# A change to a kernel

A Trainium2 kernel in Tile for eight cores. Each change is traced through the code before it is run; then its result is given, and at the end why.

## The inputs

From the reference program:

~~~python
kernel_name = 'mk_conv_attn_hybrid_d2_conv_nchw512_r2_44bffa'
~~~

The reference program's inputs, by name, type and shape, before any split over the cores:

~~~text
x: bfloat16 [4, 256, 32, 32]
L0_conv_wq: bfloat16 [32, 256]
L0_conv_wk: bfloat16 [32, 256]
L0_conv_wv: bfloat16 [256, 256]
L0_conv_gamma: bfloat16 [1]
L1_attn_gn_scale: bfloat16 [256]
L1_attn_gn_bias: bfloat16 [256]
L1_attn_w_qkv: bfloat16 [256, 768]
L1_attn_b_qkv: bfloat16 [768]
L1_attn_w_proj: bfloat16 [256, 256]
L1_attn_b_proj: bfloat16 [256]
L1_ffn_Wr: bfloat16 [256, 8]
L1_ffn_br: bfloat16 [8]
L1_ffn_W1: bfloat16 [8, 256, 1024]
L1_ffn_b1: bfloat16 [8, 1024]
L1_ffn_W2: bfloat16 [8, 1024, 256]
L1_ffn_b2: bfloat16 [8, 256]
~~~

## The kernel

This version passes the check below.

~~~python
import numpy as np
from contextlib import ExitStack
from concourse import mybir, bass
from concourse.libnrt import PhysicalAddress, get_dma_mask_from_physical, logical_to_physical_core_id
from concourse.kernels.custom_comms.operand import DstId, remote_transfer
F32 = mybir.dt.float32
BF = mybir.dt.bfloat16
I32 = mybir.dt.int32
I16 = mybir.dt.int16
A = mybir.ActivationFunctionType
ALU = mybir.AluOpType
AX = mybir.AxisListType
PSUM = bass.MemoryType.PSUM
ET = mybir.EngineType
NG = 2
TG = 256
CAP = 64
NS = 8 * CAP
SAFE = 80.0
def input_shard_spec():
    return {"x": (("core_a", "core_b"), None, None, None)}
def bc(ap, axis, n):
    u = ap.unsqueeze(axis)
    shp = list(u.shape)
    shp[axis] = n
    return u.to_broadcast(shp)
def phys_of(arm, logical):
    return logical_to_physical_core_id(logical, arm.node_id_4, trn_type="TRN2")
def send(arm, dst_phys, remote_sem, src, dst, one=False):
    pa = PhysicalAddress.from_phys(dst_phys)
    mask = get_dma_mask_from_physical(arm.pa.phys, dst_phys)
    return remote_transfer(
        dst_ids=[DstId(rid=pa.rid, pnc=pa.pnc)],
        dma_engine_mask=mask & -mask if one else mask,
        remote_sem=remote_sem.sem, src=src, dst=dst)
def n_engines(src_phys, dst_phys):
    return bin(get_dma_mask_from_physical(src_phys, dst_phys)).count("1")
def kernel(tc, ins, outs):
    nc = tc.nc
    ins = {k: v[tuple(slice(None) for _ in v.shape)] for k, v in ins.items()}
    pid = nc.sync.partition_id()
    half = pid % 2
    GROUP = [list(range(8))]
    with ExitStack() as es:
        cp = es.enter_context(tc.tile_pool(name="const", bufs=1))
        wk = es.enter_context(tc.tile_pool(name="work", bufs=2))
        pp = es.enter_context(tc.tile_pool(name="pbuf", bufs=4))
        l0cm = tc.tile_pool(name="l0", bufs=1)
        lp = l0cm.__enter__()
        psS = es.enter_context(tc.tile_pool(name="psS", bufs=2, space=PSUM))
        psA = es.enter_context(tc.tile_pool(name="psA", bufs=2, space=PSUM))
        psG = es.enter_context(tc.tile_pool(name="psG", bufs=2, space=PSUM))
        es.enter_context(tc.manual_schedule(engines={ET.PE, ET.Activation, ET.DVE, ET.SP}))
        def S():
            return psS.tile([128, 2, 512], F32, name="S", tag="S")
        def ACC():
            return psA.tile([128, 512], F32, name="acc", tag="acc")
        def GEN(shape, dt=F32):
            return psG.tile(shape, dt, name="gen", tag="gen")
        cols = [0.0]
        def mm(out, lhsT, rhs, **kw):
            n = 1
            for d in rhs.shape[1:]:
                n *= d
            cols[0] += n * rhs.shape[0] / 128
            nc.tensor.matmul(out, lhsT, rhs, **kw)
        nc.scalar.preload_act_table_set("natural_log_exp_and_others")
        wqk_sb = cp.tile([64, 256], BF, name="wqk_sb")
        nc.scalar.dma_start(out=wqk_sb[0:32], in_=ins["L0_conv_wq"])
        nc.scalar.dma_start(out=wqk_sb[32:64], in_=ins["L0_conv_wk"])
        x_sb = lp.tile([128, 2, 1024], BF, name="x_sb")
        xs = ins["x"][0].rearrange("(t p) h w -> p t (h w)", p=128)
        nc.sync.dma_start(out=x_sb[:, :, 0:512], in_=xs[:, :, bass.ds(half * 512, 512)])
        nc.sync.dma_start(out=x_sb[:, :, 512:1024], in_=xs[:, :, bass.ds(512 - half * 512, 512)])
        wv_sb = cp.tile([128, 2, 256], BF, name="wv_sb")
        nc.sync.dma_start(out=wv_sb[:], in_=ins["L0_conv_wv"].rearrange("(t p) c -> p t c", p=128))
        gam = cp.tile([128, 1], BF, name="gam")
        nc.scalar.dma_start(out=gam[:], in_=ins["L0_conv_gamma"].unsqueeze(0).to_broadcast([128, 1]))
        wqkv_sb = lp.tile([128, 2, 768], BF, name="wqkv_sb")
        nc.sync.dma_start(out=wqkv_sb[:], in_=ins["L1_attn_w_qkv"].rearrange("(t p) c -> p t c", p=128))
        gns = cp.tile([128, 2], BF, name="gns")
        gnb = cp.tile([128, 2], BF, name="gnb")
        nc.sync.dma_start(out=gns[:], in_=ins["L1_attn_gn_scale"].rearrange("(t p) -> p t", p=128))
        nc.sync.dma_start(out=gnb[:], in_=ins["L1_attn_gn_bias"].rearrange("(t p) -> p t", p=128))
        bq_sb = cp.tile([1, 768], BF, name="bq_sb")
        nc.sync.dma_start(out=bq_sb[:], in_=ins["L1_attn_b_qkv"].unsqueeze(0))
        wp_sb = cp.tile([128, 2, 256], BF, name="wp_sb")
        nc.sync.dma_start(out=wp_sb[:], in_=ins["L1_attn_w_proj"].rearrange("(t p) c -> p t c", p=128))
        bp_sb = cp.tile([1, 256], BF, name="bp_sb")
        nc.sync.dma_start(out=bp_sb[:], in_=ins["L1_attn_b_proj"].unsqueeze(0))
        br_sb = cp.tile([1, 8], BF, name="br_sb")
        nc.sync.dma_start(out=br_sb[:], in_=ins["L1_ffn_br"].unsqueeze(0))
        wr_sb = cp.tile([128, 2, 8], BF, name="wr_sb")
        nc.sync.dma_start(out=wr_sb[:], in_=ins["L1_ffn_Wr"].rearrange("(t p) c -> p t c", p=128))
        b1_sb = cp.tile([8, 1024], BF, name="b1_sb")
        nc.sync.dma_start(out=b1_sb[:], in_=ins["L1_ffn_b1"])
        b2bc = cp.tile([128, 4, 256], BF, name="b2bc")
        for r in range(2):
            nc.sync.dma_start(out=b2bc[64 * r:64 * r + 64], in_=ins["L1_ffn_b2"].rearrange("(p r) c -> r p c", r=2)[r].unsqueeze(0).to_broadcast([64, 4, 256]))
        W1 = [cp.tile([128, 2, 1024], BF, name=f"w1_{e}") for e in range(8)]
        W2 = [cp.tile([128, 8, 256], BF, name=f"w2_{e}") for e in range(8)]
        def load_w1(e):
            nc.sync.dma_start(out=W1[e][:], in_=ins["L1_ffn_W1"][e].rearrange("(t p) h -> p t h", p=128))
        def load_w2(e):
            nc.sync.dma_start(out=W2[e][:], in_=ins["L1_ffn_W2"][e].rearrange("(t p) c -> p t c", p=128))
        NEARLY = 5
        for e in range(NEARLY):
            load_w1(e)
        jmp = cp.tile([128, 128], F32, name="jmp")
        nc.gpsimd.iota(jmp[:], pattern=[[1, 128]], base=0, channel_multiplier=-1, allow_small_or_imprecise_dtypes=True)
        warm = cp.tile([128, 512], BF, name="warm")
        nc.vector.memset(warm[:], 0.0)
        onesb = cp.tile([128, 128], BF, name="onesb")
        nc.vector.memset(onesb[:], 1.0)
        quart = cp.tile([128, 1], BF, name="quart")
        nc.vector.memset(quart[:], 0.125)
        eps5 = cp.tile([128, 1], F32, name="eps5")
        nc.vector.memset(eps5[:], 1e-5)
        identb = cp.tile([128, 128], BF, name="identb")
        nc.vector.tensor_scalar(identb[:], jmp[:], 0.0, None, op0=ALU.is_equal)
        identf = cp.tile([128, 128], F32, name="identf")
        nc.vector.tensor_scalar(identf[:], jmp[:], 0.0, None, op0=ALU.is_equal)
        v0 = lp.tile([128, 8, 257], BF, name="v0")
        nc.gpsimd.memset(v0[:, :, 256:257], 1.0)
        mhalf = cp.tile([128, 2], F32, name="mhalf")
        nc.gpsimd.memset(mhalf[:], -0.5)
        jg = cp.tile([128, 16, 8], I32, name="jg")
        nc.gpsimd.iota(jg[:], pattern=[[8, 16], [0, 8]], base=0, channel_multiplier=-1)
        jgf = cp.tile([128, 128], F32, name="jgf")
        nc.gpsimd.tensor_copy(jgf[:], jg[:].rearrange("p a b -> p (a b)"))
        U = cp.tile([128, 128], BF, name="U")
        nc.gpsimd.tensor_scalar(U[:], jmp[:], 0.0, None, op0=ALU.is_gt)
        v1 = cp.tile([128, 8, 8, 33], BF, name="v1")
        nc.gpsimd.memset(v1[:, :, :, 32:33], 1.0)
        g1 = cp.tile([128, 128], F32, name="g1")
        nc.gpsimd.tensor_scalar(g1[:], jgf[:], 0.0, 1.0 / 8192, op0=ALU.is_le, op1=ALU.mult)
        g2 = cp.tile([128, 128], F32, name="g2")
        nc.gpsimd.tensor_scalar(g2[:], jgf[:], -8.0, None, op0=ALU.is_gt)
        Gm = cp.tile([128, 128], F32, name="Gm")
        nc.gpsimd.tensor_tensor(Gm[:], g1[:], g2[:], op=ALU.mult)
        hm2 = cp.tile([128, 2], F32, name="hm2")
        nc.gpsimd.memset(hm2[:], 0.0)
        for q4 in range(4):
            nc.gpsimd.memset(hm2[32 * q4:32 * q4 + 32, q4 % 2:q4 % 2 + 1], 1.0)
        gnsf = cp.tile([128, 2], F32, name="gnsf")
        nc.gpsimd.tensor_copy(gnsf[:], gns[:])
        wru = lp.tile([128, 2, 3, 256], BF, name="wru")
        for k in range(2):
            nc.gpsimd.tensor_copy(wru[:, k].rearrange("p t (h d) -> p t h d", h=8), wqkv_sb[:, k].rearrange("p (h t d) -> p t h d", h=8, t=3))
        bq3 = cp.tile([1, 3, 256], BF, name="bq3")
        nc.gpsimd.tensor_copy(bq3[:].rearrange("p t (h d) -> p t h d", h=8), bq_sb[:].rearrange("p (h t d) -> p t h d", h=8, t=3))
        iot = cp.tile([128, NS], I16, name="iot")
        nc.gpsimd.iota(iot[:], pattern=[[1, NS]], base=1, channel_multiplier=0)
        eid = cp.tile([128, 8], F32, name="eid")
        nc.gpsimd.iota(eid[:], pattern=[[1, 8]], base=0, channel_multiplier=0, allow_small_or_imprecise_dtypes=True)
        off2 = cp.tile([128, 2, 8], F32, name="off2")
        nc.gpsimd.iota(off2[:], pattern=[[0, 2], [CAP, 8]], base=1, channel_multiplier=0, allow_small_or_imprecise_dtypes=True)
        pw = S()
        def dummy(n, i=0, w=512):
            for _ in range(n):
                mm(pw[:, i, 0:w], warm[:, 0:128], warm[:, 0:w], start=True, stop=True, skip_group_check=True)
        dummy(5)
        pt = GEN([128, 2, 64], BF)
        for k in range(2):
            nc.tensor.transpose(pt[:, k], wqk_sb[:, k * 128:(k + 1) * 128], identb[0:64, 0:64])
        wqT = cp.tile([128, 2, 4, 32], BF, name="wqT")
        wkT = cp.tile([128, 2, 4, 32], BF, name="wkT")
        nc.vector.tensor_copy(wkT[:], bc(pt[:, :, 32:64], 2, 4))
        nc.vector.tensor_copy(wqT[:], bc(pt[:, :, 0:32], 2, 4))
        dummy(2)
        qT0 = lp.tile([128, 1024], BF, name="qT0")
        kT0 = lp.tile([128, 512], BF, name="kT0")
        gk0 = ACC()
        for k in range(2):
            mm(gk0[:], wkT[:, k].rearrange("p a b -> p (a b)"), x_sb[:, k, 0:512], start=(k == 0), stop=(k == 1))
        gq0 = ACC()
        for k in range(2):
            mm(gq0[:], wqT[:, k].rearrange("p a b -> p (a b)"), x_sb[:, k, 0:512], start=(k == 0), stop=(k == 1))
        nc.scalar.copy(kT0[:], gk0[:])
        for h in range(2):
            nc.vector.tensor_copy(qT0[:, h * 256:(h + 1) * 256], gq0[:, h * 256:(h + 1) * 256])
        pt2 = GEN([128, 2, 256], BF)
        for k in range(2):
            for o in range(2):
                nc.tensor.transpose(pt2[:, k, o * 128:(o + 1) * 128], wv_sb[:, o, k * 128:(k + 1) * 128], identb[:])
        wvT = cp.tile([128, 2, 256], BF, name="wvT")
        nc.scalar.copy(wvT[:], pt2[:])
        gq1 = GEN([128, 512])
        for k in range(2):
            mm(gq1[:], wqT[:, k].rearrange("p a b -> p (a b)"), x_sb[:, k, 512:1024], start=(k == 0), stop=(k == 1))
        gamf = cp.tile([128, 1], F32, name="gamf")
        nc.vector.tensor_copy(gamf[:], gam[:])
        nc.vector.tensor_copy(qT0[:, 512:1024], gq1[:])
        def l0_scores(ip):
            s = S()
            for r in range(2):
                ib = 2 * ip + r
                rg = 32 * (ib % 4)
                mm(s[:, r], qT0[rg:rg + 32, ib * 128:(ib + 1) * 128], kT0[rg:rg + 32, :], start=True, stop=True)
            return s
        def l0_v(ip):
            g = GEN([128, 2, 256])
            for r in range(2):
                ib = 2 * ip + r
                for k in range(2):
                    mm(g[:, r], x_sb[:, k, ib * 128:(ib + 1) * 128], wvT[:, k], start=(k == 0), stop=(k == 1))
            nc.vector.tensor_scalar(v0[:, 2 * ip:2 * ip + 2, 0:256], g[:], gamf[:], None, op0=ALU.mult)
        P0 = [pp.tile([128, 2, 512], BF, name="P", tag="P") for _ in range(4)]
        os_ = [ACC(), ACC()]
        def l0_exp(ip, s):
            nc.scalar.activation(P0[ip][:], s[:], A.Exp)
        def l0_pv(jb, ip):
            for r in range(2):
                ib = 2 * ip + r
                mm(os_[jb][:, 0:257], P0[ip][:, r, jb * 128:(jb + 1) * 128], v0[:, ib], start=(ib == 0), stop=(ib == 7))
        s0 = l0_scores(0)
        l0_exp(0, s0)
        l0_v(0)
        s1 = l0_scores(1)
        l0_exp(1, s1)
        l0_v(1)
        s2 = l0_scores(2)
        l0_exp(2, s2)
        l0_pv(0, 0)
        l0_pv(1, 0)
        l0_v(2)
        s3 = l0_scores(3)
        l0_exp(3, s3)
        l0_pv(0, 1)
        l0_pv(1, 1)
        l0_v(3)
        l0_pv(0, 2)
        l0_pv(1, 2)
        xT = lp.tile([128, 4, 256], BF, name="xT")
        g = GEN([128, 4, 256], BF)
        for r in range(4):
            for k in range(2):
                nc.tensor.transpose(g[:, r, k * 128:(k + 1) * 128], x_sb[:, k, r * 128:(r + 1) * 128], identb[:])
        nc.scalar.copy(xT[:], g[:])
        l0_pv(0, 3)
        l0_pv(1, 3)
        os_ += [GEN([128, 512]), GEN([128, 512])]
        for jb in (2, 3):
            for ip in range(4):
                l0_pv(jb, ip)
        t0 = lp.tile([128, 4, 256], F32, name="t0")
        t1b = lp.tile([128, 4, 256], BF, name="t1b")
        sqt = lp.tile([128, 4, 256], BF, name="sqt")
        base = cp.tile([128, 4, 256], F32, name="base")
        junk = lp.tile([128, 256], BF, name="junk")
        sm, ss, den, deni, mean, msq, var, rl, rs, nm2, r1 = ([lp.tile([128, 2], F32, name=f"{n}{i}") for i in range(2)] for n in (
            "sm", "ss", "den", "deni", "mean", "msq", "var", "rl", "rs", "nm2", "r1"))
        def den_of(jb):
            i, c = jb // 2, slice(jb % 2, jb % 2 + 1)
            nc.vector.tensor_scalar(den[i][:, c], os_[jb][:, 256:257], 1e-30, None, op0=ALU.max)
        def rec_of(jb):
            i, c = jb // 2, slice(jb % 2, jb % 2 + 1)
            nc.vector.reciprocal(deni[i][:, c], den[i][:, c])
        def t0_of(jb):
            i, c = jb // 2, slice(jb % 2, jb % 2 + 1)
            nc.vector.scalar_tensor_tensor(t0[:, jb], os_[jb][:, 0:256], deni[i][:, c], xT[:, jb], op0=ALU.mult, op1=ALU.add, accum_out=sm[i][:, c])
        def sq_of(jb):
            i, c = jb // 2, slice(jb % 2, jb % 2 + 1)
            nc.scalar.activation(junk[:], t0[:, jb], A.Square, accum_out=ss[i][:, c])
        def mean_of(i):
            nc.vector.tensor_scalar(mean[i][:], sm[i][:], 1.0 / 256, None, op0=ALU.mult)
        def msq_of(i):
            nc.vector.tensor_tensor(msq[i][:], mean[i][:], mean[i][:], op=ALU.mult)
        def var_of(i):
            nc.vector.scalar_tensor_tensor(var[i][:], ss[i][:], 1.0 / 256, msq[i][:], op0=ALU.mult, op1=ALU.subtract)
        def rs_of(i):
            nc.scalar.activation(rl[i][:], var[i][:], A.Ln, bias=eps5[:])
            nc.scalar.activation(rs[i][:], rl[i][:], A.Exp, scale=-0.5)
        def t1_of(jb):
            i, c = jb // 2, slice(jb % 2, jb % 2 + 1)
            nc.vector.tensor_scalar(t1b[:, jb], t0[:, jb], mean[i][:, c], rs[i][:, c], op0=ALU.subtract, op1=ALU.mult)
        def sqt_of(jb):
            nc.vector.tensor_tensor(sqt[:, jb], t1b[:, jb], t1b[:, jb], op=ALU.mult)
        pw = S()
        cst = S()
        pm = cst[:, 0, 0:16]
        pb = cst[:, 0, 16:22]
        pwr = cst[:, 0, 32:48].rearrange("p (k e) -> p k e", k=2)
        for k in range(2):
            mm(pm[:, 0:8], onesb[:], wr_sb[:, k], start=(k == 0), stop=(k == 1), skip_group_check=True)
        mm(pm[:, 8:16], onesb[0:1, :], br_sb[:], start=True, stop=True, skip_group_check=True)
        dummy(2)
        for g in range(2):
            for t in range(3):
                c = 3 * g + t
                for k in range(2):
                    mm(pb[:, c:c + 1], wru[:, k, t, g * 128:(g + 1) * 128], gnb[:, k:k + 1], start=(k == 0), stop=False, skip_group_check=True)
                mm(pb[:, c:c + 1], bq3[0:1, t, g * 128:(g + 1) * 128], onesb[0:1, 0:1], start=False, stop=True, skip_group_check=True)
        dummy(3)
        den_of(0)
        den_of(1)
        rec_of(0)
        rec_of(1)
        t0_of(0)
        sq_of(0)
        t0_of(1)
        sq_of(1)
        den_of(2)
        mean_of(0)
        rec_of(2)
        msq_of(0)
        t0_of(2)
        sq_of(2)
        var_of(0)
        rs_of(0)
        den_of(3)
        rec_of(3)
        t0_of(3)
        sq_of(3)
        t1_of(0)
        mean_of(1)
        t1_of(1)
        msq_of(1)
        var_of(1)
        rs_of(1)
        sqt_of(0)
        sqt_of(1)
        t1_of(2)
        t1_of(3)
        nc.scalar.activation(sqt[:, 2], t1b[:, 2], A.Square)
        sqt_of(3)
        hTo = cp.tile([128, 1024], BF, name="hTo")
        hTp = cp.tile([128, 1024], BF, name="hTp")
        sto = cp.tile([128, 4], F32, name="sto")
        stp = cp.tile([128, 4], F32, name="stp")
        pst = ACC()
        gT_ = [GEN([128, 512], BF), GEN([128, 512], BF)]
        def stat_mm(i, src, jb, first):
            for k in range(2):
                c = 2 * k + i
                mm(pst[:, c:c + 1], src[:, jb, k * 128:(k + 1) * 128], onesb[:, 0:1], start=(first and k == 0), stop=(jb == 3), skip_group_check=True)
        for jb in range(4):
            for k in range(2):
                nc.tensor.transpose(gT_[k][:, jb * 128:(jb + 1) * 128], t1b[:, jb, k * 128:(k + 1) * 128], identb[:])
            stat_mm(0, t1b, jb, jb == 0)
            if jb == 1:
                dummy(2)
        for jb in range(4):
            stat_mm(1, sqt, jb, False)
        nc.vector.tensor_copy(sto[:], pst[:, 0:4])
        nc.scalar.copy(hTo[:, 0:512], gT_[0][:])
        nc.vector.tensor_copy(hTo[:, 512:1024], gT_[1][:])
        with tc.collective(replica_groups=GROUP, shared_outs=[hTp[:], stp[:]], sems=2) as cc:
            for arm in tc.SwitchCoreId([ET.Pool], n=512):
                peer = phys_of(arm, arm.logical ^ 1)
                cc.remote_dma_fused([send(arm, peer, cc.sems[0], sto[:], stp[:], one=True)])
                cc.remote_dma_fused([send(arm, peer, cc.sems[1], hTo[:], hTp[:])])
            cc.wait_inc(cc.sems[0], 1, acquire=[stp[:]])
            cc.wait_inc(cc.sems[1], 16, acquire=[hTp[:]])
        gate = cp.tile([128, 4], F32, name="gate")
        nc.sync.dma_start(out=gate[:], in_=stp[:])
        dummy(2)
        pbc = GEN([128, 256])
        gw = GEN([128, 2, 256], BF)
        for k in range(2):
            for c in range(2):
                nc.tensor.transpose(gw[:, c, k * 128:(k + 1) * 128], wp_sb[:, k, c * 128:(c + 1) * 128], identb[:])
        dummy(4)
        bqk = cp.tile([128, 6], F32, name="bqk")
        nc.vector.tensor_copy(bqk[:], pb)
        cm = cp.tile([128, 8], F32, name="cm")
        nc.vector.tensor_scalar(cm[:], pm[:, 0:8], 1.0 / 256, None, op0=ALU.mult)
        brb = cp.tile([128, 8], F32, name="brb")
        nc.vector.tensor_copy(brb[:], pm[:, 8:16])
        wpT = lp.tile([128, 2, 256], BF, name="wpT")
        nc.scalar.copy(wpT[:], gw[:])
        wrf = cp.tile([128, 2, 8], F32, name="wrf")
        nc.vector.tensor_copy(wrf[:], wr_sb[:])
        wrc = cp.tile([128, 2, 8], F32, name="wrc")
        nc.vector.tensor_tensor(wrc[:], wrf[:], bc(cm[:], 1, 2), op=ALU.subtract)
        vbc = cp.tile([128, 2], BF, name="vbc")
        nc.vector.tensor_copy(vbc[:], bqk[:].rearrange("p (g t) -> p g t", t=3)[:, :, 2])
        wr2 = cp.tile([128, 2, 2, 8], BF, name="wr2")
        nc.vector.tensor_copy(wr2[:, 0], wrc[:])
        nc.vector.tensor_tensor(wr2[:, 1], wrc[:], wr2[:, 0], op=ALU.subtract)
        mm(pbc[:], onesb[0:1, :], bp_sb[:], start=True, stop=False)
        for k in range(2):
            mm(pbc[:], vbc[:, k:k + 1].to_broadcast([128, 128]), wp_sb[:, k], start=False, stop=(k == 1))
        prow = cp.tile([128, 256], F32, name="prow")
        nc.scalar.copy(prow[:], pbc[:])
        wr3 = cp.tile([128, 2, 3, 256], BF, name="wr3")
        nc.vector.tensor_scalar(wr3[:, 0], wru[:, 0], gnsf[:, 0:1], None, op0=ALU.mult)
        nc.scalar.activation(wr3[:, 1], wru[:, 1], A.Copy, scale=gnsf[:, 1:2])
        bqm = cp.tile([128, 1], F32, name="bqm")
        nc.vector.tensor_tensor(bqm[:], bqk[:, 0:1], hm2[:, 1:2], op=ALU.mult)
        for i in range(2):
            nc.vector.tensor_scalar(r1[i][:], rs[i][:], 1.0, None, op0=ALU.add)
            nc.vector.scalar_tensor_tensor(nm2[i][:], mean[i][:], -1.0, rs[i][:], op0=ALU.mult, op1=ALU.mult)
        gg = ACC()
        ggv = gg[:, 0:4].rearrange("p (k i) -> p k i", k=2)
        mm(gg[:, 0:4], Gm[:], sto[:], start=True, stop=False)
        mm(gg[:, 0:4], Gm[:], stp[:], start=False, stop=True)
        gmu = cp.tile([128, 2, 2], F32, name="gmu")
        nc.vector.tensor_copy(gmu[:], ggv)
        gb_ = cp.tile([128, 2], F32, name="gb_")
        nc.vector.scalar_tensor_tensor(gb_[:], gmu[:, :, 0], -1.0, gmu[:, :, 0], op0=ALU.mult, op1=ALU.mult)
        gvar = cp.tile([128, 2], F32, name="gvar")
        nc.vector.tensor_tensor(gvar[:], gb_[:], gmu[:, :, 1], op=ALU.add)
        gl_ = cp.tile([128, 2], F32, name="gl_")
        nc.scalar.activation(gl_[:], gvar[:], A.Ln, bias=eps5[:])
        grs = cp.tile([128, 2], F32, name="grs")
        nc.scalar.activation(grs[:], gl_[:], A.Exp, scale=-0.5)
        for k in range(2):
            for c in range(2):
                for i in range(2):
                    mm(pwr[:, k], wpT[:, c, k * 128:(k + 1) * 128], wr2[:, i, c], start=(c == 0 and i == 0), stop=(c == 1 and i == 1), skip_group_check=True)
        dummy(6)
        hn = [cp.tile([128, 2, 512], BF, name=f"hn{i}") for i in range(2)]
        wpr = cp.tile([128, 2, 2, 8], BF, name="wpr")
        def norm_h(i, lo, n):
            for k in range(2):
                nc.vector.tensor_scalar(hn[i][:, k, lo:lo + n], (hTo, hTp)[i][:, k * 512 + lo:k * 512 + lo + n], gmu[:, k, 0:1], grs[:, k:k + 1], op0=ALU.subtract, op1=ALU.mult)
        norm_h(0, 0, 256)
        norm_h(0, 256, 256)
        base2 = cp.tile([128, 2, 4, 256], BF, name="base2")
        for jb in range(4):
            i, c = jb // 2, slice(jb % 2, jb % 2 + 1)
            nc.gpsimd.tensor_scalar(base[:, jb], t0[:, jb], r1[i][:, c], nm2[i][:, c], op0=ALU.mult, op1=ALU.add)
        for jb in range(4):
            nc.gpsimd.tensor_tensor(base[:, jb], base[:, jb], prow[:], op=ALU.add)
            nc.gpsimd.tensor_copy(base2[:, 0, jb], base[:, jb])
            nc.gpsimd.tensor_tensor(base2[:, 1, jb], base[:, jb], base2[:, 0, jb], op=ALU.subtract)
        qm = [cp.tile([128, 2, 512], BF, name=f"qm{g}") for g in range(2)]
        kT = [cp.tile([128, 1024], BF, name=f"kT{g}") for g in range(2)]
        def q_mm(g, lo, n, tile):
            for k in range(2):
                mm(tile[:, 0:n], wr3[:, k, 0, g * 128:(g + 1) * 128], hn[0][:, k, lo:lo + n], start=(k == 0), stop=(k == 1))
        def k_mm(g, ch, tile):
            for k in range(2):
                mm(tile[:], wr3[:, k, 1, g * 128:(g + 1) * 128], hn[ch][:, k], start=(k == 0), stop=(k == 1))
        def make_k(g, ch):
            gk = GEN([128, 512])
            k_mm(g, ch, gk)
            nc.vector.tensor_scalar(kT[g][:, ch * 512:(ch + 1) * 512], gk[:], bqk[:, 3 * g + 1:3 * g + 2], None, op0=ALU.add)
        def make_v(ip):
            g = GEN([128, 2, 256])
            for r in range(2):
                b = 2 * ip + r
                for k in range(2):
                    mm(g[:, r], hn[b // 4][:, k, (b % 4) * 128:(b % 4 + 1) * 128], wr3[:, k, 2], start=(k == 0), stop=(k == 1))
            nc.vector.tensor_copy(v1[:, 2 * ip:2 * ip + 2, :, 0:32], g[:].rearrange("p a (h d) -> p a h d", h=8))
        gk_ = GEN([128, 512])
        gq_ = ACC()
        q_mm(0, 0, TG, gq_)
        for lo in (0, 256):
            for k in range(2):
                mm(gk_[:, lo:lo + 256], wr3[:, k, 1, 0:128], hn[0][:, k, lo:lo + 256], start=(k == 0), stop=(k == 1), skip_group_check=True)
        nc.vector.tensor_scalar(qm[0][:, 0, 0:TG], gq_[:, 0:TG], bqk[:, 0:1], hm2[:, 0:1], op0=ALU.add, op1=ALU.mult)
        nc.scalar.activation(qm[0][:, 1, 0:TG], gq_[:, 0:TG], A.Identity, bias=bqm[:], scale=hm2[:, 1:2])
        nc.scalar.activation(kT[0][:, 0:256], gk_[:, 0:256], A.Identity, bias=bqk[:, 1:2])
        nc.vector.tensor_scalar(kT[0][:, 256:512], gk_[:, 256:512], bqk[:, 1:2], None, op0=ALU.add)
        nc.vector.tensor_copy(wpr[:, 0], pwr)
        norm_h(1, 0, 512)
        nc.vector.tensor_tensor(wpr[:, 1], pwr, wpr[:, 0], op=ALU.subtract)
        dummy(2)
        for e in range(8):
            if e >= NEARLY:
                load_w1(e)
            load_w2(e)
        SCALE = float(1.0 / np.sqrt(32.0))
        baseT = cp.tile([128, 2, 2, 512], BF, name="baseT")
        lb = cp.tile([128, 4, 8], F32, name="lb")
        b1T = cp.tile([128, 8, 8], BF, name="b1T")
        def prep():
            make_v(0)
            make_k(0, 1)
            yield
            gq = GEN([128, 512])
            q_mm(1, 0, 512, gq)
            qt = wk.tile([128, 512], BF, name="qt")
            nc.vector.tensor_scalar(qt[:], gq[:], bqk[:, 3:4], None, op0=ALU.add)
            for a in range(2):
                nc.vector.tensor_scalar(qm[1][:, a], qt[:], hm2[:, a:a + 1], None, op0=ALU.mult)
            yield
            make_v(1)
            yield
            make_k(1, 0)
            yield
            make_v(2)
            yield
            make_k(1, 1)
            yield
            make_v(3)
            yield
            gq = GEN([128, 512])
            q_mm(0, TG, TG, gq)
            for a in range(2):
                nc.vector.tensor_scalar(qm[0][:, a, TG:2 * TG], gq[:, 0:TG], bqk[:, 0:1], hm2[:, a:a + 1], op0=ALU.add, op1=ALU.mult)
            yield
            for i in range(2):
                for c in range(2):
                    gt = GEN([128, 512], BF)
                    for nb in range(4):
                        nc.tensor.transpose(gt[:, nb * 128:(nb + 1) * 128], base2[:, i, nb, c * 128:(c + 1) * 128], identb[:])
                    if i == 0:
                        nc.vector.tensor_scalar(baseT[:, i, c], gt[:], 0.0, None, op0=ALU.add)
                    else:
                        nc.vector.tensor_copy(baseT[:, i, c], gt[:])
                    yield
            pl = GEN([128, 4, 8])
            for nb in range(4):
                first = True
                for (i, j) in ((0, 0), (0, 1), (1, 0)):
                    for c in range(2):
                        mm(pl[:, nb], baseT[:, i, c, nb * 128:(nb + 1) * 128], wr2[:, j, c], start=first, stop=(i == 1 and c == 1), skip_group_check=True)
                        first = False
                if nb % 2:
                    if nb == 3:
                        nc.vector.tensor_copy(lb[:], pl[:])
                    yield
            gb = GEN([128, 8, 8], BF)
            for hb in range(8):
                nc.tensor.transpose(gb[:, hb], b1_sb[:, hb * 128:(hb + 1) * 128], identb[0:8, 0:8])
            nc.vector.tensor_copy(b1T[:], gb[:])
            yield
        G = [dict(t=t) for t in range(NG)]
        for t in range(NG):
            G[t]["att"] = cp.tile([128, 2, 256], BF, name=f"att{t}")
            G[t]["attT"] = cp.tile([128, 2, 256], BF, name=f"attT{t}")
            G[t]["t2"] = cp.tile([128, 2, 256], F32, name=f"t2_{t}")
            G[t]["t2T"] = cp.tile([128, 2, 256], F32, name=f"t2T_{t}")
            G[t]["DT"] = cp.tile([128, 4, 256], BF, name=f"DT{t}")
            G[t]["ob"] = cp.tile([128, 2, 256], BF, name=f"ob{t}")
        l0cm.__exit__(None, None, None)
        lp2 = es.enter_context(tc.tile_pool(name="late", bufs=1, reuse_waits="tile"))
        hpool = es.enter_context(tc.tile_pool(name="hpool", bufs=5, reuse_waits="tile"))
        hpre, gT = {}, {}
        every = lp2.tile([128, 7, 2, 2, 256], BF, name="every")
        def norm_group(t, g, ov):
            att = G[t]["att"]
            rc = wk.tile([128, 2, 4], F32, name="arc")
            nc.vector.reciprocal(rc[:], ov[:, :, :, 32])
            for nb in range(2):
                nc.vector.tensor_tensor(att[:, nb, g * 128:(g + 1) * 128].rearrange("p (h d) -> p h d", h=4), ov[:, nb, :, 0:32], bc(rc[:, nb], 2, 32), op=ALU.mult)
        def att_T(t, k):
            ga = GEN([128, 256], BF)
            for nb in range(2):
                nc.tensor.transpose(ga[:, nb * 128:(nb + 1) * 128], G[t]["att"][:, nb, k * 128:(k + 1) * 128], identb[:])
            nc.vector.tensor_copy(G[t]["attT"][:, k], ga[:])
        def front(t):
            d = G[t]
            attT, t2, t2T = d["attT"], d["t2"], d["t2T"]
            att_T(t, 1)
            yield
            gp = GEN([128, 2, 256])
            gl = GEN([128, 2, 8])
            for nb in range(2):
                for k in range(2):
                    mm(gp[:, nb], attT[:, k, nb * 128:(nb + 1) * 128], wp_sb[:, k], start=(k == 0), stop=(k == 1), skip_group_check=True)
            for nb in range(2):
                for k in range(2):
                    for i in range(2):
                        mm(gl[:, nb], attT[:, k, nb * 128:(nb + 1) * 128], wpr[:, i, k], start=(k == 0 and i == 0), stop=(k == 1 and i == 1), skip_group_check=True)
            mv = wk.tile([128, 2, 2], F32, name="fmv")
            rs = wk.tile([128, 2], F32, name="frs")
            bs = wk.tile([128, 2, 6], F32, name="fbs")
            for nb in range(2):
                nc.vector.tensor_tensor(t2[:, nb], gp[:, nb], base[:, 2 * t + nb], op=ALU.add)
            for nb in range(2):
                nc.vector.bn_stats(bs[:, nb], t2[:, nb])
            for nb in range(2):
                nc.vector.bn_aggr(mv[:, nb], bs[:, nb])
            la = wk.tile([128, 2, 8], F32, name="la")
            nc.vector.tensor_tensor(la[:], gl[:], lb[:, 2 * t:2 * t + 2], op=ALU.add)
            ve = wk.tile([128, 2], F32, name="ve")
            nc.vector.tensor_scalar(ve[:], mv[:, :, 1], 1e-5, None, op0=ALU.add)
            nc.gpsimd.tensor_tensor(rs[:], ve[:], mhalf[:], op=ALU.pow)
            xt = wk.tile([128, 2, 256], BF, name="xt")
            for nb in range(2):
                nc.gpsimd.tensor_scalar(xt[:, nb], t2[:, nb], mv[:, nb, 0:1], rs[:, nb:nb + 1], op0=ALU.subtract, op1=ALU.mult)
            yield
            gpT = GEN([128, 2, 256])
            for c in range(2):
                for k in range(2):
                    mm(gpT[:, c], wp_sb[:, k, c * 128:(c + 1) * 128], attT[:, k], start=(k == 0), stop=(k == 1), skip_group_check=True)
            nc.vector.tensor_tensor(t2T[:], gpT[:], baseT[:, 0, :, t * TG:(t + 1) * TG], op=ALU.add)
            nc.gpsimd.tensor_tensor(t2T[:], t2T[:], baseT[:, 1, :, t * TG:(t + 1) * TG], op=ALU.add)
            yield
            lg = wk.tile([128, 2, 8], F32, name="lg")
            for nb in range(2):
                nc.vector.scalar_tensor_tensor(lg[:, nb], la[:, nb], rs[:, nb:nb + 1], brb[:], op0=ALU.mult, op1=ALU.add)
            m8 = wk.tile([128, 2, 8], F32, name="m8")
            i8 = wk.tile([128, 2, 8], mybir.dt.uint32, name="i8")
            oh = wk.tile([128, 2, 8], BF, name="oh")
            for nb in range(2):
                nc.vector.max(m8[:, nb], lg[:, nb])
            for nb in range(2):
                nc.vector.max_index(i8[:, nb], m8[:, nb], lg[:, nb])
            nc.vector.tensor_tensor(oh[:], bc(eid[:], 1, 2), i8[:, :, 0:1].to_broadcast([128, 2, 8]), op=ALU.is_equal)
            yield
            gx = GEN([128, 2, 2, 8])
            mm(gx[:, :, 0], U[:], bc(oh[:, 0], 1, 2), start=True, stop=True, skip_group_check=True)
            mm(gx[:, :, 1], onesb[:], bc(oh[:, 0], 1, 2), start=True, stop=False, skip_group_check=True)
            mm(gx[:, :, 1], U[:], bc(oh[:, 1], 1, 2), start=False, stop=True, skip_group_check=True)
            ohk = wk.tile([128, 2, 8], F32, name="ohk")
            nc.vector.scalar_tensor_tensor(ohk[:], gx[:, 0], float(CAP), oh[:], op0=ALU.is_lt, op1=ALU.mult)
            gx3 = wk.tile([128, 2, 8], F32, name="gx3")
            slot = wk.tile([128, 2], F32, name="slot")
            gxo = wk.tile([128, 2, 8], F32, name="gxo")
            nc.vector.tensor_tensor(gxo[:], gx[:, 1], off2[:], op=ALU.add)
            nc.vector.tensor_tensor(gx3[:], gxo[:], ohk[:], op=ALU.mult)
            nc.vector.tensor_reduce(slot[:], gx3[:], axis=AX.X, op=ALU.add)
            D = wk.tile([128, 2, NS], BF, name="D")
            for nb in range(2):
                nc.vector.tensor_scalar(D[:, nb], iot[:], slot[:, nb:nb + 1], None, op0=ALU.is_equal)
            yield
            xg = wk.tile([128, 2, NS], BF, name="xg")
            gs = [GEN([128, NS]), GEN([128, NS])]
            for k in range(2):
                for nb in range(2):
                    mm(gs[k][:], xt[:, nb, k * 128:(k + 1) * 128], D[:, nb], start=(nb == 0), stop=(nb == 1))
            nc.vector.tensor_copy(xg[:, 0], gs[0][:])
            if t == 1:
                nc.scalar.copy(xg[:, 1], gs[1][:])
            else:
                nc.vector.tensor_copy(xg[:, 1], gs[1][:])
            d["xg"] = xg
            d["D"] = D
            yield
        def make_DT(t, eng):
            d = G[t]
            gd = GEN([128, 4, 256], BF)
            for sb in range(4):
                for nb in range(2):
                    nc.tensor.transpose(gd[:, sb, nb * 128:(nb + 1) * 128], d["D"][:, nb, sb * 128:(sb + 1) * 128], identb[:])
            if eng is nc.scalar:
                nc.scalar.copy(d["DT"][:], gd[:])
            else:
                nc.vector.tensor_copy(d["DT"][:], gd[:])
        def w1_mm(t, e, g):
            for hb in range(8):
                for k in range(2):
                    mm(g[:, hb], W1[e][:, k, hb * 128:(hb + 1) * 128], G[t]["xg"][:, k, e * CAP:(e + 1) * CAP], start=(k == 0), stop=(k == 1), skip_group_check=True)
        def w1_one(t, e):
            g = GEN([128, 8, CAP])
            w1_mm(t, e, g)
            if e % 2 == 0:
                hpre[t, e // 2] = hpool.tile([128, 2, 8, CAP], BF, name="hpre", tag="hpre")
            nc.vector.tensor_tensor(hpre[t, e // 2][:, e % 2], g[:], bc(b1T[:, :, e], 2, CAP), op=ALU.add)
        def w1_all(t):
            for e in range(8):
                w1_one(t, e)
                w1_done.append(e)
                yield
        def gelu_pair(t, p):
            gT[t, p] = hpool.tile([128, 2, 8, CAP], BF, name="gT", tag="gT")
            nc.scalar.activation(gT[t, p][:], hpre[t, p][:], A.Gelu)
        def w2_pair(t, p, gy, first):
            for hb in range(8):
                for r in range(2):
                    e = 2 * p + r
                    mm(gy[64 * r:64 * r + 64, :], gT[t, p][:, r, hb], W2[e][:, hb], start=(hb == 0 and first), stop=(hb == 7), skip_group_check=True)
        def y_pair(t, p, Y, gz):
            for c in range(2):
                mm(gz[:, c], Y[:, c * 128:(c + 1) * 128], G[t]["DT"][:, p], start=(p == 0 and c == 0), stop=(p == 3), skip_group_check=True)
        def finish_group(t, gz):
            d = G[t]
            for c in range(2):
                nc.vector.tensor_tensor(d["ob"][:, c], gz[:, c], d["t2T"][:, c], op=ALU.add)
        steps = [(t, g, m) for t in range(NG) for g in range(2) for m in range(8)]
        def scores(i, n=0):
            t, g, m = steps[i]
            s = S()
            w = min(512, int(n - cols[0] - 512))
            if w >= 64:
                mm(s[:, 1, 0:w], warm[:, 0:128], warm[:, 0:w], start=True, stop=True, skip_group_check=True)
            cols[0] = 0.0
            for b in range(2):
                mm(s[:, b].rearrange("p (a n) -> p a n", a=2), kT[g][64 * b:64 * b + 64, m * 128:(m + 1) * 128], qm[g][64 * b:64 * b + 64, :, t * TG:(t + 1) * TG], start=True, stop=True, skip_group_check=True)
            return s
        pend = [scores(0), scores(1)]
        fill = []
        w1_done = []
        def run_fill(n=1):
            for _ in range(n):
                while fill:
                    try:
                        next(fill[0])
                        break
                    except StopIteration:
                        fill.pop(0)
        def spaced(gen, gaps):
            for n in gaps:
                next(gen, None)
                for _ in range(n):
                    yield
            yield from gen
        def late_norm(t, g, o):
            def gen():
                norm_group(t, g, o)
                yield
                if g == 0:
                    att_T(t, 0)
                    yield
            return gen()
        fill.append(prep())
        def pv(i, P):
            t, g, m = steps[i]
            if m == 0:
                acc = ACC()
                ovs[t, g] = acc[:, 0:264].rearrange("p (n h d) -> p n h d", n=2, h=4)
            for h in range(4):
                for nb in range(2):
                    mm(ovs[t, g][:, nb, h], P[:, h, nb * 128:(nb + 1) * 128], v1[:, m, 4 * g + h], start=(m == 0 and h == 0 and nb == 0), stop=(m == 7 and h == 3 and nb == 1), skip_group_check=True)
        ovs = {}
        prev = None
        for i, (t, g, m) in enumerate(steps):
            P = pp.tile([128, 4, TG], BF, name="P", tag="P")
            nc.scalar.activation(P[:].rearrange("p a b -> p (a b)"), pend[i][:].rearrange("p a b -> p (a b)"), A.Exp, scale=SCALE)
            if i:
                pv(i - 1, prev)
                if m == 0:
                    tl, gl_ = steps[i - 1][0:2]
                    fill.insert(0, late_norm(tl, gl_, ovs[tl, gl_]))
                    if (tl, gl_) == (0, 1):
                        fill += [spaced(front(0), (1, 1, 3, 1, 2)), w1_all(0)]
            run_fill(2 if i in (9, 17, 24) else 1)
            if i + 2 < len(steps):
                pend.append(scores(i + 2, 950))
            prev = P
        pv(len(steps) - 1, prev)
        Ys = [[lp2.tile([128, 256], BF, name=f"Y{t}{p}") for p in range(4)] for t in range(NG)]
        def w2_Y(t, p):
            gy = ACC()
            w2_pair(t, p, gy[:, 0:256], True)
            nc.vector.tensor_tensor(Ys[t][p][:], gy[:, 0:256], b2bc[:, p], op=ALU.add)
        def w1_pair(t, p):
            d = G[t]
            s = S()
            sv = s[:].rearrange("p r (a b) -> p r a b", a=8)
            for r in range(2):
                w1_mm(t, 2 * p + r, sv[:, r])
            hpre[t, p] = hpool.tile([128, 2, 8, CAP], BF, name="hpre", tag="hpre")
            nc.vector.tensor_tensor(hpre[t, p][:], sv, bc(b1T[:, :, 2 * p:2 * p + 2].rearrange("p h e -> p e h"), 3, CAP), op=ALU.add)
            gelu_pair(t, p)
        norm_group(1, 1, ovs[1, 1])
        if len(w1_done) % 2:
            w1_one(0, len(w1_done))
            w1_done.append(len(w1_done))
        w2q = []
        for p in range(len(w1_done) // 2):
            gelu_pair(0, p)
            w2q.append(p)
        left = list(range(len(w1_done) // 2, 4))
        def more_w1(n):
            for _ in range(n):
                if left:
                    p = left.pop(0)
                    w1_pair(0, p)
                    w2q.append(p)
        pendY = []
        def more_w2(n):
            for _ in range(n):
                if w2q:
                    p = w2q.pop(0)
                    gy = ACC()
                    w2_pair(0, p, gy[:, 0:256], True)
                    pendY.append((p, gy))
        def more_Y():
            while pendY:
                p, gy = pendY.pop(0)
                nc.vector.tensor_tensor(Ys[0][p][:], gy[:, 0:256], b2bc[:, p], op=ALU.add)
        f1 = front(1)
        next(f1)
        next(f1)
        more_w1(1)
        more_w2(1)
        next(f1)
        more_w1(4)
        more_w2(1)
        next(f1)
        next(f1)
        more_Y()
        more_w2(1)
        next(f1)
        more_Y()
        make_DT(0, nc.scalar)
        w1_pair(1, 0)
        w1_pair(1, 1)
        more_w2(4)
        more_Y()
        make_DT(1, nc.scalar)
        gz0 = GEN([128, 2, 256])
        for p in range(4):
            y_pair(0, p, Ys[0][p], gz0)
        w1_pair(1, 2)
        w2_Y(1, 0)
        w1_pair(1, 3)
        finish_group(0, gz0)
        w2_Y(1, 1)
        gz1 = GEN([128, 2, 256])
        y_pair(1, 0, Ys[1][0], gz1)
        w2_Y(1, 2)
        y_pair(1, 1, Ys[1][1], gz1)
        w2_Y(1, 3)
        y_pair(1, 2, Ys[1][2], gz1)
        y_pair(1, 3, Ys[1][3], gz1)
        finish_group(1, gz1)
        ovw = outs[0].rearrange("b (k p) h w -> p b k (h w)", p=128)
        with tc.collective(replica_groups=GROUP, shared_outs=[every[:]], sems=14, stream="out") as cc:
            for t in range(NG):
                ob = G[t]["ob"]
                for arm in tc.SwitchCoreId([ET.Pool, ET.SP], n=512):
                    rank = arm.logical % 8
                    root = phys_of(arm, arm.logical - rank)
                    if rank:
                        cc.remote_dma_fused([send(arm, root, cc.sems[7 * t + rank - 1], ob[:], every[:, rank - 1, t])])
                    else:
                        if t == 0:
                            cc.wait_entry_barrier(synchronizes=[every[:]])
                        nc.sync.dma_start(out=ovw[:, 0, :, t * TG:(t + 1) * TG], in_=ob[:])
                        for r in (1, 2, 4, 5, 6, 3, 7):
                            cc.wait_inc(cc.sems[7 * t + r - 1], n_engines(phys_of(arm, arm.logical + r), root), acquire=[every[:, r - 1, t]])
                            lo = (r % 2) * 512 + t * TG
                            nc.sync.dma_start(out=ovw[:, r // 2, :, lo:lo + TG], in_=every[:, r - 1, t])
~~~

## The check

Each version is built for the chip and then run in the instruction-level simulator with its race detector on. The run must end, and the outputs must be finite and agree with the reference within bounds. A version can fail by a data race, a semaphore race, a deadlock, NaN or inf, wrong values, a read of memory that it has not written, or a refusal by the build. The simulator fills memory that was never written with NaN and refuses most reads of bytes that still belong to an earlier tile. Tile gives a tile its slot at its first write; tiles of one tag take their slots in the order in which the code first writes them, while other ready work may be reordered; a deadlock over slots is found when the kernel is built.

## Change 1, to the kernel above

~~~diff
--- before.py
+++ after.py
@@ -16,7 +16,7 @@
 TG = 256
 CAP = 64
 NS = 8 * CAP
-SAFE = 80.0
+DEN_LO, DEN_HI = 1e-20, 1e34
 def input_shard_spec():
     return {"x": (("core_a", "core_b"), None, None, None)}
 def bc(ap, axis, n):
@@ -112,8 +112,6 @@
         nc.vector.memset(warm[:], 0.0)
         onesb = cp.tile([128, 128], BF, name="onesb")
         nc.vector.memset(onesb[:], 1.0)
-        quart = cp.tile([128, 1], BF, name="quart")
-        nc.vector.memset(quart[:], 0.125)
         eps5 = cp.tile([128, 1], F32, name="eps5")
         nc.vector.memset(eps5[:], 1e-5)
         identb = cp.tile([128, 128], BF, name="identb")
@@ -124,6 +122,8 @@
         nc.gpsimd.memset(v0[:, :, 256:257], 1.0)
         mhalf = cp.tile([128, 2], F32, name="mhalf")
         nc.gpsimd.memset(mhalf[:], -0.5)
+        mone = cp.tile([128, 1], F32, name="mone")
+        nc.gpsimd.memset(mone[:], -1.0)
         jg = cp.tile([128, 16, 8], I32, name="jg")
         nc.gpsimd.iota(jg[:], pattern=[[8, 16], [0, 8]], base=0, channel_multiplier=-1)
         jgf = cp.tile([128, 128], F32, name="jgf")
@@ -320,6 +320,19 @@
         rs_of(1)
         sqt_of(0)
         sqt_of(1)
+        bad0 = lp.tile([128, 4], BF, name="bad0")
+        for i in range(2):
+            hi = lp.tile([128, 2], F32, name=f"bhi{i}")
+            lo = lp.tile([128, 2], F32, name=f"blo{i}")
+            nc.gpsimd.tensor_scalar(hi[:], den[i][:], DEN_HI, None, op0=ALU.is_gt)
+            nc.gpsimd.tensor_scalar(lo[:], den[i][:], DEN_LO, None, op0=ALU.is_lt)
+            nc.gpsimd.tensor_tensor(bad0[:, 2 * i:2 * i + 2], hi[:], lo[:], op=ALU.add)
+        pf0 = ACC()
+        for c in range(4):
+            mm(pf0[0:1, 0:1], bad0[:, c:c + 1], onesb[:, 0:1], start=(c == 0), stop=(c == 3))
+        flag0 = lp.tile([1, 1], I32, name="flag0")
+        nc.scalar.copy(flag0[:], pf0[0:1, 0:1])
+        unsafe0 = nc.values_load(flag0[0:1, 0:1], engines=(ET.PE, ET.Activation, ET.Pool), min_val=0, max_val=512)
         t1_of(2)
         t1_of(3)
         nc.scalar.activation(sqt[:, 2], t1b[:, 2], A.Square)
@@ -345,6 +358,74 @@
         nc.vector.tensor_copy(sto[:], pst[:, 0:4])
         nc.scalar.copy(hTo[:, 0:512], gT_[0][:])
         nc.vector.tensor_copy(hTo[:, 512:1024], gT_[1][:])
+        def slow_l0():
+            with tc.tile_pool(name="slow0", bufs=1) as sp:
+                sT = sp.tile([128, 1024], F32, name="sT")
+                pe = sp.tile([128, 1024], BF, name="pe")
+                pn = sp.tile([128, 1024], BF, name="pn")
+                pT = sp.tile([128, 8, 128], BF, name="pT")
+                av = sp.tile([128, 256], F32, name="av")
+                mx = sp.tile([128, 512], F32, name="mx")
+                df = sp.tile([128, 512], F32, name="df")
+                nmx = sp.tile([128, 1], F32, name="nmx")
+                ds = sp.tile([128, 1], F32, name="ds")
+                rds = sp.tile([128, 1], F32, name="rds")
+                for jb in range(4):
+                    i, c = jb // 2, slice(jb % 2, jb % 2 + 1)
+                    for hh in range(2):
+                        g = GEN([128, 512])
+                        mm(g[:], kT0[0:32, jb * 128:(jb + 1) * 128], qT0[0:32, hh * 512:(hh + 1) * 512], start=True, stop=True)
+                        nc.scalar.copy(sT[:, hh * 512:(hh + 1) * 512], g[:])
+                    n = 512
+                    a, b = sT[:, 0:n], sT[:, n:2 * n]
+                    while n:
+                        nc.gpsimd.tensor_tensor(df[:, 0:n], a, b, op=ALU.subtract)
+                        nc.gpsimd.tensor_scalar(df[:, 0:n], df[:, 0:n], 0.0, None, op0=ALU.is_gt)
+                        nc.gpsimd.tensor_tensor(mx[:, 0:n], a, df[:, 0:n], op=ALU.mult)
+                        nc.gpsimd.tensor_scalar(df[:, 0:n], df[:, 0:n], -1.0, 1.0, op0=ALU.mult, op1=ALU.add)
+                        nc.gpsimd.tensor_tensor(df[:, 0:n], b, df[:, 0:n], op=ALU.mult)
+                        nc.gpsimd.tensor_tensor(mx[:, 0:n], mx[:, 0:n], df[:, 0:n], op=ALU.add)
+                        n //= 2
+                        a, b = mx[:, 0:n], mx[:, n:2 * n]
+                    nc.gpsimd.tensor_scalar(nmx[:], mx[:, 0:1], -1.0, None, op0=ALU.mult)
+                    nc.scalar.activation(pe[:], sT[:], A.Exp, bias=nmx[:], accum_out=ds[:])
+                    nc.gpsimd.tensor_tensor(rds[:], ds[:], mone[:], op=ALU.pow)
+                    nc.scalar.activation(pn[:], pe[:], A.Copy, scale=rds[:])
+                    for hh in range(2):
+                        g = GEN([128, 4, 128], BF)
+                        for q in range(4):
+                            nc.tensor.transpose(g[:, q], pn[:, (4 * hh + q) * 128:(4 * hh + q + 1) * 128], identb[:])
+                        nc.scalar.copy(pT[:, 4 * hh:4 * hh + 4], g[:])
+                    g = GEN([128, 256])
+                    for ib in range(8):
+                        mm(g[:], pT[:, ib], v0[:, ib, 0:256], start=(ib == 0), stop=(ib == 7))
+                    nc.scalar.copy(av[:], g[:])
+                    nc.gpsimd.tensor_tensor(t0[:, jb], av[:], xT[:, jb], op=ALU.add)
+                    nc.scalar.activation(junk[:], t0[:, jb], A.Copy, accum_out=sm[i][:, c])
+                    nc.scalar.activation(junk[:], t0[:, jb], A.Square, accum_out=ss[i][:, c])
+                for i in range(2):
+                    nc.gpsimd.tensor_scalar(mean[i][:], sm[i][:], 1.0 / 256, None, op0=ALU.mult)
+                    nc.gpsimd.tensor_tensor(msq[i][:], mean[i][:], mean[i][:], op=ALU.mult)
+                    nc.gpsimd.tensor_scalar(var[i][:], ss[i][:], 1.0 / 256, 1e-5, op0=ALU.mult, op1=ALU.add)
+                    nc.gpsimd.tensor_tensor(var[i][:], var[i][:], msq[i][:], op=ALU.subtract)
+                    nc.gpsimd.tensor_tensor(rs[i][:], var[i][:], mhalf[:], op=ALU.pow)
+                for jb in range(4):
+                    i, c = jb // 2, slice(jb % 2, jb % 2 + 1)
+                    nc.gpsimd.tensor_scalar(t1b[:, jb], t0[:, jb], mean[i][:, c], rs[i][:, c], op0=ALU.subtract, op1=ALU.mult)
+                    nc.gpsimd.tensor_tensor(sqt[:, jb], t1b[:, jb], t1b[:, jb], op=ALU.mult)
+                g = GEN([128, 4])
+                for (j, src) in ((0, t1b), (1, sqt)):
+                    for k in range(2):
+                        for jb in range(4):
+                            mm(g[:, 2 * k + j:2 * k + j + 1], src[:, jb, k * 128:(k + 1) * 128], onesb[:, 0:1], start=(j == 0 and k == 0 and jb == 0), stop=(jb == 3), skip_group_check=True)
+                nc.scalar.copy(sto[:], g[:])
+                for k in range(2):
+                    g = GEN([128, 512], BF)
+                    for jb in range(4):
+                        nc.tensor.transpose(g[:, jb * 128:(jb + 1) * 128], t1b[:, jb, k * 128:(k + 1) * 128], identb[:])
+                    nc.scalar.copy(hTo[:, k * 512:(k + 1) * 512], g[:])
+        with tc.If(unsafe0 > 0):
+            slow_l0()
         with tc.collective(replica_groups=GROUP, shared_outs=[hTp[:], stp[:]], sems=2) as cc:
             for arm in tc.SwitchCoreId([ET.Pool], n=512):
                 peer = phys_of(arm, arm.logical ^ 1)
~~~

### Trace

1. Hunks in order.
   - `SAFE` becomes `DEN_LO, DEN_HI`.
   - `quart` and its memset go.
   - `mone` [128,1] F32 is added in `cp`, memset on Pool to -1.0.
   - After `sqt_of(1)`: `bad0`, `bhi*`, `blo*` and `flag0` in `lp`, one ACC tile `pf0` (tag acc, 2 slots), four matmuls, a ScalarE copy to I32, and a `values_load` for PE, Activation and Pool.
   - After the `hTo` copies: `slow_l0` with pool `slow0` (bufs=1) and GEN tiles, inside `tc.If(unsafe0 > 0)`. It rewrites `t0`, `sm`, `ss`, `mean`, `msq`, `var`, `rs`, `t1b`, `sqt`, `sto`, `hTo`, `junk`.

2. Removed names. Neither `SAFE` nor `quart` appears in any later line, and `quart`'s memset fed no other tile. Nothing dangles.

3. Do the new flags read written bytes? `den_of(0..3)` all stand above the hunk, so `den[0]` and `den[1]` have both columns filled. `bad0[:, 2 * i:2 * i + 2]` writes columns 0:2 and then 2:4, and the matmuls read columns 0, 1, 2, 3. Pool reads and writes SBUF only. The values 0 and 1 are exact in BF16. Closed by `for i in range(2)` covering four columns.

4. ACC slots. First writes in order: gk0 slot 0, gq0 slot 1, os_[0] slot 0, os_[1] slot 1, pf0 slot 0, pst slot 1, gg slot 0. pf0 needs os_[0] free; its last readers are `den_of(0)` and `t0_of(0)`, both emitted earlier on DVE. pst needs os_[1], last read by `t0_of(1)`, also earlier. gg needs pf0, last read by the `flag0` copy. No later instruction is needed to free an earlier slot.

5. Can the load of the flag close a cycle? The chain is den (DVE), Pool compares, PE pf0, ACT flag0, then register loads on PE, ACT and Pool. PE's work just before pf0 is the dummies and the `pm`/`pb` matmuls, which read, among others, weights and Pool's `wru`, `bq3` copies. ACT's work before flag0 is Square and `rs_of`, fed by DVE. DVE reaches `sqt_of(1)` without needing PE work placed after pf0. `t1_of(2)` needs `rs[1]`, which precedes flag0 on ACT. No edge runs backwards, so no cycle appears.

6. Operands of the flag. `mm(pf0[0:1, 0:1], bad0[:, c:c + 1], onesb[:, 0:1], ...)` has K=128, M=1, N=1, BF16 in and FP32 out, with `start` only at c=0. Each den can be too high or too low but not both, so the sum is at most 4·128 = 512, matching `max_val=512`. ScalarE reads PSUM and writes I32 to SBUF, which the PSUM access table allows.

7. Is the branch taken? The passing code already divides by these denominators, formed without a maximum subtracted, and its outputs agree with the reference. An ordinary denominator of 1024 exponentials is far from both 1e-20 and 1e34. The input draw is not printed, so the slow body is also checked.

8. Slow body, scores. `kT0[0:32, jb*128...]` against `qT0[0:32, hh*512...]` gives sT[j, i], the transpose of `l0_scores`, whose contraction in `l0_pv` runs over i. For jb=0, hh=0 the output is 512 FP32, one bank. At jb=3 the keys end at column 512, the width of kT0.

9. The maximum loop. First trip n=512: a=sT[0:512], b=sT[512:1024], output mx[0:512]. Second trip n=256: a=mx[0:256] is overwritten by a·mask in place, b=mx[256:512] is intact. Middle trip n=16: halves 0:16 and 16:32. Last trip n=1 uses mx[0:1] and mx[1:2]. Then `n //= 2` gives 0 and the line `a, b = mx[:, 0:n], mx[:, n:2 * n]` forms two empty slices before the loop ends. Would that refuse the build? No instruction receives them; whether forming an empty access pattern raises is not printed. This stays an open risk, not a finding.

10. Softmax and product. `accum_out=ds[:]` is FP32, and `pow` with `mone` gives 1/ds. pn is transposed in two groups of four into pT[i, 8, j], and `v0[:, ib, 0:256]` already carries gamma. `t0 = av + xT` matches `t0_of`. Every Pool operand is SBUF; PSUM is read by ScalarE alone, and PE writes it. DVE has no instruction in the body, which agrees with the engine list of `values_load`.

11. Statistics. Columns are `2 * k + j`, the layout `stat_mm` uses with c = 2k + i. One start at j=k=jb=0 clears the bank's bits; each later column's first write finds its bit clear and overwrites, as the Trainium skill's PSUM page states for disjoint columns. `hTo` gets 0:512 and 512:1024. `r1` and `nm2` are computed after the block, so they see the rewritten `mean` and `rs`.

12. GEN slots inside the block. Two are live at most, and each has a ScalarE copy as its only reader before the next but one is written. The earlier gT_ tiles are released by the copies into `hTo`, placed before the If.

13. Space in bytes per partition, small tiles rounded to 32. cp 141024; work 2·6848 = 13696; pbuf 8192; subtotal 162912. l0 is 30112 with the new small tiles. slow0 is 4096+2048+2048+2048+1024+2048+2048+96 = 15456. Total 208480, against about 208 KiB, leaving about 4,400. Later, late 18432 and hpool 20480 give 201824. Both fit.

14. Ordering across the If and the sends. `cc.remote_dma_fused` reads `sto` and `hTo` after the block, and their writers, inside or outside it, are all traced tile accesses, so Tile places the waits. `slow0` closes before `l0cm.__exit__`, so pool nesting is a stack. Its bytes may be reused by `hpool`; the reuse waits are the builder's, and every slow0 accessor is a traced instruction.

15. The Python counter. Slow-body `mm` calls raise `cols[0]`, but `scores(0)` uses n=0, giving a negative w, and then resets it. The filler widths later are unchanged.

16. Weighing. No certain fault was met. The riskiest new access is the conditional rewrite of `hTo` and `sto` just before the remote sends; it is closed by `with tc.If(unsafe0 > 0)` standing before the collective on traced tiles. Residual doubt lies in the empty slice of step 9, in the 4.5 KiB margin and in the runtime branch under manual scheduling. The forecast is that it passes.

Verdict before the run: it passes the check (chance of passing: 68 in 100).

### Result

The version passed the check.

## Why change 1 passed

A near version read memory that it had not written, or went out of bounds:

~~~text
concourse.bass_interp.WorkerFailure: Worker process crashed during simulation: 1 (exit code 1), 2 (exit code 1), 3 (exit code 1), 4 (exit code 1), 5 (exit code 1), 6 (exit code 1), 7 (exit code 1), 8 (exit code 1)
Worker 1 raised RuntimeError: Attempt to read data for sbuf tensor den0_362 (id: 79) accessed memory that's uninitialized
(The other workers' errors are in this exception's `raised`, and on stderr.)
~~~

From that version to this one:

~~~diff
--- before.py
+++ after.py
@@ -293,15 +293,4 @@
                 mm(pb[:, c:c + 1], bq3[0:1, t, g * 128:(g + 1) * 128], onesb[0:1, 0:1], start=False, stop=True, skip_group_check=True)
         dummy(3)
-        bad0 = lp.tile([128, 4], BF, name="bad0")
-        for i in range(2):
-            hi = lp.tile([128, 2], F32, name=f"bhi{i}")
-            lo = lp.tile([128, 2], F32, name=f"blo{i}")
-            nc.gpsimd.tensor_scalar(hi[:], den[i][:], DEN_HI, None, op0=ALU.is_gt)
-            nc.gpsimd.tensor_scalar(lo[:], den[i][:], DEN_LO, None, op0=ALU.is_lt)
-            nc.gpsimd.tensor_tensor(bad0[:, 2 * i:2 * i + 2], hi[:], lo[:], op=ALU.add)
-        pf0 = ACC()
-        for c in range(4):
-            mm(pf0[0:1, 0:1], bad0[:, c:c + 1], onesb[:, 0:1], start=(c == 0), stop=(c == 3))
-        flag0 = lp.tile([1, 1], I32, name="flag0")
         den_of(0)
         den_of(1)
@@ -332,4 +321,15 @@
         sqt_of(0)
         sqt_of(1)
+        bad0 = lp.tile([128, 4], BF, name="bad0")
+        for i in range(2):
+            hi = lp.tile([128, 2], F32, name=f"bhi{i}")
+            lo = lp.tile([128, 2], F32, name=f"blo{i}")
+            nc.gpsimd.tensor_scalar(hi[:], den[i][:], DEN_HI, None, op0=ALU.is_gt)
+            nc.gpsimd.tensor_scalar(lo[:], den[i][:], DEN_LO, None, op0=ALU.is_lt)
+            nc.gpsimd.tensor_tensor(bad0[:, 2 * i:2 * i + 2], hi[:], lo[:], op=ALU.add)
+        pf0 = ACC()
+        for c in range(4):
+            mm(pf0[0:1, 0:1], bad0[:, c:c + 1], onesb[:, 0:1], start=(c == 0), stop=(c == 3))
+        flag0 = lp.tile([1, 1], I32, name="flag0")
         nc.scalar.copy(flag0[:], pf0[0:1, 0:1])
         unsafe0 = nc.values_load(flag0[0:1, 0:1], engines=(ET.PE, ET.Activation, ET.Pool), min_val=0, max_val=512)
~~~

The easiest place to break was the first read of `den`. `nc.gpsimd.tensor_scalar(hi[:], den[i][:], DEN_HI, None, op0=ALU.is_gt)` reads both columns of `den[0]` and `den[1]`. Those columns are written only by `den_of`, whose line ends `den[i][:, c], os_[jb][:, 256:257], 1e-30, None, op0=ALU.max)`, one column per call. In this version `den_of(0)` to `den_of(3)` all stand before the `bad0` block, which follows `sqt_of(1)`. Each Pool compare therefore has an earlier traced write to wait for.

The near version put the same block right after `dummy(3)`, before `den_of(0)`. The first compare, with `i` = 0, then had no earlier write of `den[0]`. The message names exactly that tile: "sbuf tensor den0_362 ... uninitialized". The two versions differ only in that position.

The rule comes from the code's order and the message. Tile tracks read-after-write from traced accesses, so a read traced before the write cannot wait for it.

Other risks close too. `pf0` takes the slot of `os_[0]`, whose readers `den_of(0)` and `t0_of(0)` are emitted before it. The build took the slow body. Its taken branch is not shown to have run.

On a chip. No chip run of this version is shown, and a pass in the simulator leaves that open.

The trace in hindsight. The forecast was right. Step 3 decided it: "`den_of(0..3)` all stand above the hunk", which is exactly the order that the near version lacked. Step 16 ranked the `hTo`/`sto` rewrite as riskiest instead, though step 3 had closed the real place.

One false number: step 16's "4.5 KiB margin". Step 13's own margin of about 4,400 bytes is about 4.3 KiB. Step 13's sums recount correctly: 141024, 13696, 30112, 15456, 208480 and 201824.

The result settles the empty slice of step 9 and the space: the build accepted both. It also shows that the runtime branch builds and runs under manual scheduling, on whichever path the flag chose. Whether the slow body computes right values when taken stays open (not shown to have run). Step 7 rested on an input draw that is not printed, and step 14's slot-reuse waits on the builder.

To carry over. When a safety check over per-block results is added to a hand-ordered schedule, confirm that every call writing each column it reads is traced before the check's first read; Tile cannot order a read after a write that the code issues later.
